# A change to a kernel

A Trainium2 kernel in raw Bass. Each change is traced through the code before it is run; then its result is given, and at the end why.

## The inputs

The reference program's inputs, by name, type and shape:

~~~text
x: float32 [8, 96, 64, 64]
L0_conv_in_proj_w: float32 [384, 96]
L0_conv_conv_w: float32 [192, 1, 4]
L0_conv_conv_b: float32 [192]
L0_conv_x_proj_w: float32 [38, 192]
L0_conv_dt_proj_w: float32 [192, 6]
L0_conv_dt_proj_b: float32 [192]
L0_conv_A_log: float32 [192, 16]
L0_conv_D: float32 [192]
L0_conv_out_proj_w: float32 [96, 192]
L0_conv_ln_gamma: float32 [96]
L0_conv_ln_beta: float32 [96]
L1_attn_Wqkv: float32 [96, 288]
L1_attn_bqkv: float32 [288]
L1_attn_Wff: float32 [96, 96]
L1_attn_bff: float32 [96]
L1_ffn_W1: float32 [384, 96]
L1_ffn_b1: float32 [384]
L1_ffn_W2: float32 [96, 384]
L1_ffn_b2: float32 [96]
~~~

## The kernel

This version passes the check below. Parts that the changes do not touch are left out, as marked.

~~~python
import numpy as np
import concourse.bass as bass
from concourse import mybir
from contextlib import ExitStack
B, C, L = 8, 96, 4096
INNER, STATE, TAPS, RANK = 192, 16, 4, 6
HEADS, HIDDEN = 6, 384
T = 512
CH = L // T
HALO = TAPS - 1
S = T + 1
LOW = 128
# ... lines 13 to 37 left out
NDA = 2
PAIRED = 2
OVER = 1
def build(nc, I, cols, out):
# ... lines 42 to 47 left out
    with ctx:
# ... lines 49 to 55 left out
        class Chunk:
            def __init__(self, first, batch, c):
                self.first, self.batch, self.c = first, batch, c
            def __add__(self, n):
                return Chunk(self.first, self.batch, self.c + n)
            def __sub__(self, n):
                return Chunk(self.first, self.batch, self.c - n)
        def known(k):
            return isinstance(k, int)
        def batch(k):
            return k // CH if known(k) else k.batch + k.c // CH
# ... lines 67 to 72 left out
        def inside(k):
            return 0 <= k <= LAST - CH - OVER
# ... lines 75 to 85 left out
            def at(self, k, n=None):
                return count(k, self.per, LEAD * self.per + (self.per if n is None else n))
        class ByBatch(Progress):
            def at(self, k, n=None):
                return batch(k) * self.per + (LEAD * self.per + (self.per if n is None else n))
        class Ahead(Progress):
            def at(self, k):
                return count(k, 1, LEAD + 1 - FIRST * CH)
# ... lines 94 to 116 left out
        ident, cen = idcen[:, 0, :], idcen[:, 1, :]
# ... lines 118 to 165 left out
        MT = sb("MT", [C + 1, 2, 2, C])
# ... lines 167 to 178 left out
        DA = [bank(f"DA{n}") for n in range(NDA)]
        Y, PB, G0, G1, G2, G3 = bank("Y"), bank("PB"), bank("G0"), bank("G1"), bank("G2"), bank("G3")
# ... lines 181 to 196 left out
        half_ln, half_dve = [sem("half_ln0"), sem("half_ln1")], [sem("half_dve0"), sem("half_dve1")]
# ... lines 198 to 225 left out
        post_dve = Progress("post_dve", 3)
        x1_sum, x1_done = Progress("x1_sum"), Progress("x1_done")
        fold_mm, fold_ev = ByBatch("fold_mm", 4), ByBatch("fold_ev", 4, early)
        f_apply, last_tokens = sem("f_apply"), sem("last_tokens")
        f_x2, f_cen, f_sq, f_var = (Progress(n, 1, inside) for n in ("f_x2", "f_cen", "f_sq", "f_var"))
        f_ln, f_rs, f_q8 = (Progress(n, 1, inside) for n in ("f_ln", "f_rs", "f_q8"))
# ... lines 232 to 237 left out
        by_dve = [gn_aggr, dl_done, dbu_d, scanned, gated, post_dve, f_q8, f_out, fold_ev]
        by_pe = [gn_mm, front_mm, back_mm, summed, skipped, post_mm, x1_sum, fold_mm, f_x2, f_cen, f_var, f_up, f_down]
# ... lines 240 to 247 left out
        PERS = (1, 2, 3, 4, 5, 6, 16, BLOCKS, 32)
        def iterations(eng, iteration, begin=-AHEAD, end=LAST + 1 + ON):
            for g in range(begin, end):
                iteration(g)
        def freed(progress, k, n=None):
            if not progress.exists(k):
                return False
            nc.tensor.wait_ge(progress.sem, progress.at(k, n))
            return True
        def steps_to(k, s):
# ... lines 258 to 263 stand in the diff
        def h16_of(m):
            return h16b if m in LEFT[1::2] else h16
        def rounded(m):
            return m - 2 if m in LEFT[1:] else m - 1
        def x1_of(m):
            if known(m) and m == LAST:
                return x1[:, :]
            return xt[:, m % XS, :] if early(m) else tx[:, place(m), :]
        def tokens_of(m):
            if known(m) and m == LAST:
                return th[:, :]
            return tn1[:, m % XS, :] if early(m) else tn[:, place(m), :]
# ... lines 276 to 293 left out
        def _(sp_eng):
# ... lines 295 to 304 left out
            def load_front(k):
# ... lines 306 to 309 left out
                sp_eng.dma_start(un[:, HALO - lo:HALO + T], I["x"][batch(k), :, t - lo:t + T]).then_inc(x_in, 16)
            def load_post(k):
# ... lines 312 to 316 left out
                sp_eng.dma_start(xq[0:C, :], I["x"][batch(k), :, t:t + T]).then_inc(xq_in, 16)
            def load_stats(k):
# ... lines 319 to 321 left out
                sp_eng.dma_start(xg[:, :], rows[batch(k)][:, t:t + GT]).then_inc(s_in, 16)
            def keep_x1(k):
                if not known(k) or k < LAST:
# ... lines 325 to 327 left out
                    sp_eng.dma_start(x1s[batch(k), :, t:t + T], x1).then_inc(x1_out, 16)
            def keep_th(k):
                if not known(k) or k < LAST:
                    sp_eng.wait_ge(post_dve.sem, post_dve.at(k, 2))
                    own_wait(sp_eng)
                    t = place(k) * T
                    sp_eng.dma_start(ths[batch(k), :, t:t + T], th[0:C, :]).then_inc(th_out, 16)
# ... lines 335 to 365 left out
            def spread(k, w, n, dst, landed):
# ... lines 367 to 371 left out
                if n == 0:
                    sp_eng.dma_start(dst[:, 0:QUAD, :], copies(lo_d[p, w], QUAD)).then_inc(landed[0], 16)
                else:
                    sp_eng.dma_start(dst[:, QUAD:QUADS, :], copies(hi_d[p, w], 2)).then_inc(landed[1], 16)
# ... lines 376 to 397 left out
            def load_x1(m):
# ... lines 399 to 403 left out
                sp_eng.dma_start(xt[:, m % XS, :], x1s[batch(m), :, t:t + T]).then_inc(x1_in, 16)
            def load_th(m):
                sp_eng.wait_ge(th_out, kept(m))
                sp_eng.wait_ge(f_x2.sem, f_x2.at(m - XS))
                own_wait(sp_eng)
                t = place(m) * T
                sp_eng.dma_start(tn1[0:C, m % XS, :], ths[batch(m), :, t:t + T]).then_inc(th_in, 16)
            def store(m):
# ... lines 412 to 414 left out
                sp_eng.dma_start(out[batch(m), :, t:t + T], xt[:, m % XS, :]).then_inc(o_out, 16)
# ... lines 416 to 484 left out
            for m in LEFT[OVER:]:
# ... lines 486 to 490 left out
                sp_eng.dma_start(out[batch(m), :, t:t + T], x1_of(m)).then_inc(o_out, 16)
            sp_eng.wait_ge(o_out, kept(LAST))
        @block.gpsimd
        def _(pool):
# ... lines 495 to 555 left out
                if there(g):
                    product(g, 1)
                    inputs(g, 5)
                    product(g, 2)
                    product(g, 4)
            iterations(pool, iteration)
            pool.wait_ge(hc_done.sem, hc_done.at(LAST))
            pool.wait_ge(summed.sem, summed.at(LAST, 4))
            nc.gpsimd.memset(tn[C:C + 1, 0:CH - 1, :], 1.0).then_inc(w_ready, 1)
            def late_result(m):
# ... lines 566 to 572 stand in the diff
            credit(nc.scalar, by_act)
            nc.scalar.preload_act_table_set(EXP_LN)
            act.wait_ge(w_in, 16)
            nc.scalar.activation(A[:, :], A[:, :], ACT.Exp).then_inc(w_act, 1)
            act.wait_ge(w_act, 1)
            nc.scalar.mul(A[:, :], A[:, :], -1.0).then_inc(w_act, 1)
            act.wait_ge(w_act, 2)
            act.wait_ge(w_dve, 7)
            def chunk_mean(k):
                act.wait_ge(s_in, count(k, 16, 16 - 16 * FIRST * CH))
# ... lines 583 to 592 left out
            def group_square(k, src, n):
# ... lines 594 to 596 left out
                else:
                    act.wait_ge(gn_act.sem, gn_act.at(k, 1))
                    nc.scalar.activation(gt[:, 1:2], gt[:, 0:1], ACT.Identity,
                                         bias=mv[:, batch(k) % FIRST, 1:2]).then_inc(gn_act.sem, 1)
# ... lines 601 to 663 left out
            def put_b(k, s):
# ... lines 665 to 672 left out
                nc.scalar.copy(PB[:, 0:n], Bs[:, h, w, 0:n]).then_inc(b_put.sem, steps_to(k, s))
            def put_c():
                act.wait_ge(c_in[1], count(LAST, 16, 16))
                act.wait_ge(dbu_d.sem, dbu_d.at(LAST))
                nc.scalar.copy(PB[:, :], Cs[:, 1, 1, :]).then_inc(last_c, 1)
            def decay(k, s, q):
# ... lines 679 to 683 left out
                nc.scalar.activation(DA[j % NDA][:, :], ds[:, i, :], ACT.Exp,
# ... lines 685 to 689 left out
            def inv_ln(k, n, src):
                act.wait_ge(post_mm.sem, post_mm.at(k, 2 + 2 * n))
                act.wait_ge(post_dve.sem, post_dve.at(k, 1) if n else post_dve.at(k - 1, 2))
# ... lines 693 to 704 left out
            def last_ln(n, h, src):
# ... lines 706 to 708 left out
                else:
                    act.wait_ge(post_dve.sem, post_dve.at(LAST - 1, 2))
                nc.scalar.activation(rs[:, HALVES[h]], src[0:C, HALVES[h]], ACT.Ln, bias=epsn[0:C, :])\
                    .then_inc(half_ln[h], 1)
            def last_std(n, h):
                act.wait_ge(half_ln[h], n + 1)
# ... lines 715 to 724 left out
            def square_x2(m, src):
                act.wait_ge(f_cen.sem, f_cen.at(m))
                act.wait_ge(f_var.sem, f_var.at(m - 1))
                nc.scalar.activation(fsq[:, :], src[0:C, :], ACT.Square).then_inc(f_sq.sem, 1)
            def inv_ln_x2(m, src):
                act.wait_ge(f_var.sem, f_var.at(m))
                act.wait_ge(f_q8.sem, f_q8.at(m - 1))
# ... lines 732 to 748 left out
            def result(m, src):
                act.wait_ge(f_x2.sem, f_x2.at(m))
                nc.scalar.copy(x1_of(m), src[0:C, :]).then_inc(f_out.sem, 1)
            def output(m, src):
                act.wait_ge(f_down.sem, f_down.at(m))
                used = f_x2 if m - 1 <= LAST - 12 else f_out
                before = m - 2 if m in LEFT[1:] else m - 1
                act.wait_ge(used.sem, used.at(before))
                nc.scalar.copy(y16_of(m)[:, :], src[0:C, :]).then_inc(f_y16.sem, 1)
            def output_bias(m):
                act.wait_ge(f_y16.sem, f_y16.at(m))
                nc.scalar.activation(y16[:, :], y16[:, :], ACT.Identity, bias=b2q[:, :]).then_inc(f_yb.sem, 1)
            def iteration(g):
# ... lines 762 to 768 left out
                if there(g + 1) and g > 0:
                    silu(g + 1, G3[:, :], G1[:, 0:H], G2[:, :], G1[:, H:T])
# ... lines 771 to 773 left out
                if inside(g - 12):
                    result(g - 12, G0)
                if place(g + 3) == 0 and later(g + 3):
                    group_square(g + 3, PB, 1)
# ... lines 778 to 781 left out
                if place(g + 3) == 0 and later(g + 3):
                    group_square(g + 3, PB, 2)
                if there(g):
                    decay(g, 1, 2)
                if there(g + 1):
                    state_rows(g + 1, G3)
                if there(g):
                    decay(g, 1, 3)
                if inside(g - 11):
                    output(g - 11, G1)
                if place(g + 3) == 0 and later(g + 3):
                    group_scale(g + 3, PB, 1)
                if there(g):
                    decay(g, 2, 0)
                if there(g + 1):
                    parts(g + 1, 0, G0)
                    parts(g + 1, 1, G3)
# ... lines 799 to 813 left out
                if there(g - 1):
                    inv_ln(g - 1, 0, G3)
# ... lines 816 to 837 left out
                if place(g + 3) == 0 and later(g + 3):
                    group_scale(g + 3, PB, 2)
                if inside(g - 11):
                    output_bias(g - 11)
# ... lines 842 to 853 left out
                if inside(g - 10):
                    hidden(g - 10, 1, G3)
# ... lines 856 to 872 left out
                if place(g + 3) == 0 and later(g + 3):
                    group_scale(g + 3, PB, 3)
# ... lines 875 to 880 left out
            def ending():
                k, m = LAST, LEFT[0] - 1
                inv_std(k - 1, 1)
                for h in range(2):
                    last_square(0, h, DA[h])
                token_copy(k - 1, G0)
                for h in range(2):
                    last_ln(0, h, (G3, Y)[h])
                for h in range(2):
                    last_std(0, h)
                output(m - 1, G1)
                output_bias(m - 1)
                for h in range(2):
                    last_square(1, h, DA[h])
                square_x2(m, G2)
                for h in range(2):
                    last_ln(1, h, (G3, Y)[h])
                for h in range(2):
                    last_std(1, h)
                inv_ln_x2(m, G0)
                inv_std_x2(m)
                hidden(m, 0, DA[0])
                hidden(m, 1, G3)
                hidden_bias(m, 0)
                hidden_bias(m, 1)
# ... lines 906 to 913 stand in the diff
                act.wait_ge(gn_act.sem, gn_act.at(0))
                nc.scalar.activation(un[:, HALO:], un[:, HALO:], ACT.Identity, bias=gsh[:, :],
                                     scale=gsc[:, :]).then_inc(normed.sem, 1)
                nc.scalar.preload_act_table_set(SILU)
                set_batch(0)
                for v, src in enumerate((G3, G1)):
                    act.wait_ge(front_mm.sem, front_mm.at(0, 1 + v))
                    last = nc.scalar.activation(u[:, 0, part(v)], src[:, 0:T - H * v], ACT.Silu, bias=cb[:, v:v + 1])
                    last.then_inc(silued.sem, 1)
                nc.scalar.preload_act_table_set(EXP_LN)
                act.wait_ge(w_rest, 16)
                state_rows(0, G0)
                for v in range(2):
                    act.wait_ge(front_mm.sem, front_mm.at(0, 3 + v))
                    nc.scalar.copy(z[:, 0, part(v)], DA[v][:, 0:T - H * v]).then_inc(z_kept, 1)
                norm(1)
                parts(0, 0, G3)
# ... lines 931 to 935 left out
                nc.scalar.preload_act_table_set(SILU)
                act.wait_ge(z_kept, 2)
                nc.scalar.activation(z[:, 0, :], z[:, 0, :], ACT.Silu).then_inc(silued.sem, 2)
                silu(1, G2[:, :], G1[:, 0:H], DA[0][:, :], DA[1][:, 0:H])
                act.wait_ge(w_ready, 1)
                put_b(0, 0)
                act.wait_ge(silued.sem, silued.at(1))
                decay(0, 0, 0)
            beginning()
            iterations(act, iteration, 0, LAST + 1)
# ... lines 946 to 951 stand in the diff
            inv_ln_x2(c1, LATE_VAR)
            hidden(c0, 0, LATE_UP[0])
            inv_std_x2(c1)
            square_x2(c2, LATE_CEN[c2 % 2])
            hidden(c0, 1, LATE_UP[1])
            hidden(c0, 2, LATE_UP[2])
            inv_ln_x2(c2, LATE_VAR)
            inv_std_x2(c2)
            square_x2(c3, LATE_CEN[c3 % 2])
            hidden(c1, 0, LATE_UP[0])
            hidden(c1, 1, LATE_UP[1])
            hidden(c1, 2, LATE_UP[2])
            inv_ln_x2(c3, LATE_VAR)
            inv_std_x2(c3)
            hidden(c2, 0, LATE_UP[0])
            square_x2(c4, LATE_CEN[c4 % 2])
            hidden(c2, 1, LATE_UP[1])
            hidden(c2, 2, LATE_UP[2])
            output(c0, LATE_DOWN)
            inv_ln_x2(c4, LATE_VAR)
            square_x2(c5, LATE_CEN[c5 % 2])
            hidden(c3, 0, LATE_UP[0])
            output(c1, LATE_DOWN)
            inv_std_x2(c4)
            hidden(c3, 1, LATE_UP[1])
            hidden(c3, 2, LATE_UP[2])
            inv_ln_x2(c5, LATE_VAR)
            output(c2, LATE_DOWN)
            hidden(c4, 0, LATE_UP[0])
            inv_std_x2(c5)
            square_x2(c6, LATE_CEN[c6 % 2])
            hidden(c4, 1, LATE_UP[1])
            hidden(c4, 2, LATE_UP[2])
            output(c3, LATE_DOWN)
            hidden(c5, 0, LATE_UP[0])
            inv_ln_x2(c6, LATE_VAR)
            square_x2(c7, LATE_CEN[c7 % 2])
            inv_std_x2(c6)
            hidden(c5, 1, LATE_UP[1])
            hidden(c5, 2, LATE_UP[2])
            inv_ln_x2(c7, LATE_VAR)
            output(c4, LATE_DOWN)
            inv_std_x2(c7)
            hidden(c6, 0, LATE_UP[0])
            hidden(c6, 1, LATE_UP[1])
            square_x2(c8, LATE_CEN[c8 % 2])
            hidden(c6, 2, LATE_UP[2])
            hidden(c7, 0, LATE_UP[0])
            output(c5, LATE_DOWN)
            inv_ln_x2(c8, LATE_VAR)
            hidden(c7, 1, LATE_UP[1])
            inv_std_x2(c8)
            hidden(c7, 2, LATE_UP[2])
            output(c6, LATE_DOWN)
            hidden(c8, 0, LATE_UP[0])
            hidden(c8, 1, LATE_UP[1])
            hidden(c8, 2, LATE_UP[2])
            output(c7, LATE_DOWN)
            output(c8, LATE_DOWN)
        @block.vector
        def _(dve):
# ... lines 1013 to 1058 left out
            wf = PB[0:C + 1, 0:2 * C].rearrange("p (v c) -> p v c", c=C)
# ... lines 1060 to 1062 left out
            def aggregate(k):
# ... lines 1064 to 1068 left out
                nc.vector.bn_aggr(mv[:, batch(k) % FIRST, :], bsa[:, :, :]).then_inc(gn_aggr.sem, 1)
            def inputs(k, s):
# ... lines 1071 to 1076 left out
                nc.vector.tensor_tensor(D[:, s % NDBU, :, 0:n], us[:, 0:QUAD, 0:n],
                                        PB[:, 0:n].unsqueeze(1).to_broadcast([128, QUAD, n]), ALU.mult)\
                    .then_inc(dbu_d.sem, steps_to(k, s))
            def scan(k, s, q):
# ... lines 1081 to 1091 left out
                nc.vector.tensor_tensor_scan(R[:, s, q, 1:S], DA[j % NDA][:, :], D[:, s % NDBU, q, :], before,
                                             ALU.mult, ALU.add).then_inc(scanned.sem, 1)
# ... lines 1094 to 1106 left out
            def gate(k, v):
                dve.wait_ge(summed.sem, summed.at(k, 4 + 2 * v))
                dve.wait_ge(post_mm.sem, post_mm.at(k - 1, 1))
                nc.vector.tensor_tensor(yv[:, part(v)], Y[:, 0:T - H * v], z[:, k % ZS, part(v)], ALU.mult).then_inc(gated.sem, 1)
            def scale_out(k, o):
                dve.wait_ge(post_act.sem, post_act.at(k, 2))
                nc.vector.scalar_tensor_tensor(out=o[0:C, :], in0=o[0:C, :], scalar=gam, in1=rs[:, :],
                                               op0=ALU.mult, op1=ALU.mult).then_inc(post_dve.sem, 1)
            def token_norm(k, o):
# ... lines 1116 to 1119 left out
                nc.vector.tensor_tensor(th[0:C, :], o[0:C, :], rs[:, :], ALU.mult).then_inc(post_dve.sem, 1)
# ... lines 1121 to 1124 left out
            def last_add_x(h, o):
                dve.wait_ge(half_dve[h], 1)
                dve.wait_ge(xq_in, count(LAST, 16, 16))
                nc.vector.scalar_tensor_tensor(out=x1[:, HALVES[h]], in0=o[0:C, HALVES[h]], scalar=bet, in1=x1[:, HALVES[h]],
                                               op0=ALU.add, op1=ALU.add).then_inc(half_dve[h], 1)
# ... lines 1130 to 1135 left out
            def gram(k, o):
                dve.wait_ge(post_mm.sem, post_mm.at(k, 6 if k < LAST else 1))
                dve.wait_ge(post_dve.sem, post_dve.at(k - 1))
                if place(k) == 0:
                    nc.vector.tensor_copy(G[:, :], o[0:C + 1, 0:C + 1]).then_inc(post_dve.sem, 1)
                else:
                    nc.vector.tensor_tensor(G[:, :], o[0:C + 1, 0:C + 1], G[:, :], ALU.add)\
                        .then_inc(post_dve.sem, 1)
            def fold(k, n, o):
                dve.wait_ge(fold_mm.sem, fold_mm.at(k, n))
                both = o[0:C + 1, 0:2 * C].rearrange("p (v c) -> p v c", c=C)
                if n == 1:
                    nc.vector.tensor_copy(ga[:, :], o[0:C + 1, 0:C]).then_inc(fold_ev.sem, 1)
                elif n == 2:
                    nc.vector.tensor_tensor(gk[:, :], o[0:C, 0:C], mask, ALU.mult).then_inc(fold_ev.sem, 1)
                elif n == 3:
                    nc.vector.tensor_copy(gp[0:C, :, :], both[0:C]).then_inc(fold_ev.sem, 1)
                else:
                    if there(k - CH - 1):
                        dve.wait_ge(f_x2.sem, f_x2.at(k - CH - 1))
                    nc.vector.tensor_copy(MT[:, batch(k) % 2, :, :], both).then_inc(fold_ev.sem, 1)
            def norm_x2(m, o):
# ... lines 1158 to 1160 left out
                nc.vector.tensor_tensor(q8[:, :], o[0:C, :], frs[:, :], ALU.mult, saturate=False).then_inc(f_q8.sem, 1)
            def result(m, o):
                dve.wait_ge(f_x2.sem, f_x2.at(m))
                dve.wait_ge(f_yb.sem, f_yb.at(m))
                nc.vector.tensor_tensor(x1_of(m), o[0:C, :], y16[:, :], ALU.add).then_inc(f_out.sem, 1)
            def iteration(g):
# ... lines 1167 to 1180 left out
                if place(g - 10) == 0 and early(g - 10):
                    fold(g - 10, 4, G1)
# ... lines 1183 to 1193 left out
                if there(g + 1):
                    delta(g + 1, *((G3, G0) if g < 0 else (G0, G3)))
# ... lines 1196 to 1204 left out
                if place(g - 9) == 0 and early(g - 9):
                    fold(g - 9, 1, G0)
# ... lines 1207 to 1213 left out
                if place(g - 9) == 0 and early(g - 9):
                    fold(g - 9, 2, G3)
                if there(g):
                    scan(g, 4, 1)
                    scan(g, 4, 2)
                    scan(g, 4, 3)
                    scan(g, 5, 0)
                    scan(g, 5, 1)
                if there(g + 1):
                    inputs(g + 1, 0)
                if place(g - 9) == 0 and early(g - 9):
                    fold(g - 9, 3, G2)
# ... lines 1226 to 1231 stand in the diff
                dve.wait_ge(last_c, 1)
                dve.wait_ge(scanned.sem, scanned.at(k))
                nc.vector.tensor_tensor(R[:, 5, 2:4, 0:T], R[:, 5, 2:4, 1:S],
                                        PB[:, :].unsqueeze(1).to_broadcast([128, 2, T]), ALU.mult).then_inc(last_product, 1)
                token_norm(k - 1, G0)
                result(m - 2, G2)
                gate(k, 1)
                for h in range(2):
# ... lines 1240 to 1245 stand in the diff
                for h in range(2):
# ... lines 1247 to 1256 stand in the diff
                nc.vector.tensor_copy(tT[:, 2 * h:2 * h + 2, 0:C], src[:, 2 * h * C:(2 * h + 2) * C].rearrange("p (a c) -> p a c", c=C))\
# ... lines 1258 to 1268 stand in the diff
                                        ALU.add).then_inc(f_hb.sem, 1)
            def late_hidden_round(m):
                dve.wait_ge(f_hb.sem, f_hb.at(m))
                dve.wait_ge(f_down.sem, f_down.at(m - 1))
                own_wait(nc.vector)
                nc.vector.tensor_scalar(h8[:, :, :], h16_of(m)[:, :, :], 0.0, None, ALU.max, saturate=False)\
                    .then_inc(f_h8.sem, 1)
            def late_round_part(m, n):
                dve.wait_ge(f_hb.sem, f_hb.at(m, n + 1))
                dve.wait_ge(f_down.sem, f_down.at(m - 1))
                nc.vector.tensor_scalar(h8[:, n, :], h16_of(m)[:, n, :], 0.0, None, ALU.max, saturate=False)\
                    .then_inc(late_h8, 1)
            def late_output_bias(m):
                y = y16_of(m)
                dve.wait_ge(f_y16.sem, f_y16.at(m))
                nc.vector.tensor_scalar(y[:, :], y[:, :], b2q[:, :], None, ALU.add).then_inc(f_yb.sem, 1)
                if m == LAST:
# ... lines 1286 to 1312 stand in the diff
            norm_x2(c4, LATE_CEN[c4 % 2])
            late_hidden_bias(c3, 0)
            late_hidden_bias(c3, 1)
            late_hidden_bias(c3, 2)
            late_hidden_round(c3)
# ... lines 1318 to 1331 stand in the diff
            late_hidden_round(c5)
            norm_x2(c7, LATE_CEN[c7 % 2])
            late_output_bias(c4)
            late_hidden_bias(c6, 0)
            late_hidden_bias(c6, 1)
            late_hidden_bias(c6, 2)
            late_hidden_bias(c7, 0)
            late_output_bias(c5)
            late_hidden_round(c6)
            late_hidden_bias(c7, 1)
            norm_x2(c8, LATE_CEN[c8 % 2])
            late_hidden_bias(c7, 2)
            late_hidden_round(c7)
            late_output_bias(c6)
            late_hidden_bias(c8, 0)
            late_hidden_bias(c8, 1)
            late_hidden_bias(c8, 2)
            late_round_part(c8, 0)
            late_round_part(c8, 1)
            late_round_part(c8, 2)
            late_output_bias(c7)
            late_output_bias(c8)
        @block.tensor
        def _(pe):
            mm = nc.tensor.matmul
            credit(nc.tensor, by_pe)
            def one(o, left, right):
                return mm(o, left, right, start=True, stop=True)
            def spin(n, o, left, right):
                for _ in range(n):
                    one(o[0:left.shape[1], 0:SPIN], left, right)
            ones = (tT[:, 0, 0:C], tT[:, :, :].rearrange("p a c -> p (a c)")[:, 0:SPIN])
            weights = (off_group, kept_w[:, 0:SPIN])
            def group_centre(k, o):
                pe.wait_ge(gn_aggr.sem, gn_aggr.at(k))
                mean = mv[:, batch(k) % FIRST, 0:1]
                one(o[:, 0:1], off_group, mean)
                one(o[0:C, 1:2], of_group, mean).then_inc(gn_mm.sem, 1)
            def group_var(k, o):
                pe.wait_ge(gn_act.sem, gn_act.at(k, 3))
                one(o[0:C, 0:1], of_group, gt[:, 1:2]).then_inc(gn_mm.sem, 1)
            pe.wait_ge(w_dve, 5)
            spin(8, Y, *ones)
# ... lines 1375 to 1377 left out
            spin(5, Y, *ones)
# ... lines 1379 to 1392 left out
            def z_proj(k, v, o, to=0):
                if v == 0:
                    last = one(o[:, :], wz[:, 0:LOW], un[:, HALO:])
                else:
                    for rows, cs in halves():
                        last = one(o[rows, to:to + H], wz[:, LOW:LOW + HIGH], un[:, HALO + cs.start:HALO + cs.stop])
# ... lines 1399 to 1406 left out
            def dt_proj(k, v, o):
                if k == 0 and v == 0:
                    spin(2, Y, *ones)
                pe.wait_ge(st_done.sem, st_done.at(k))
                if v == 0:
                    last = one(o[:, :], dtw[:, 0:LOW], st[:, :])
                else:
                    for rows, cs in halves():
                        last = one(o[rows, 0:H], dtw[:, LOW:LOW + HIGH], st[:, cs])
                last.then_inc(back_mm.sem, 1)
            def sum_states(k, s):
# ... lines 1418 to 1422 left out
                for q in range(QUAD):
                    if s in LOWS:
                        last = mm(Y[32 * q:32 * q + 32, :], sumsel, R[:, s, q, 0:T], start=s == 0, stop=s == 3)
                        continue
                    for rows, cs in halves():
                        at = rows.start + 32 * (q % 2)
                        last = mm(Y[at:at + 32, 0:H], sumsel, R[:, s, q, cs], start=False, stop=s == 5 and q > 1)
                last.then_inc(summed.sem, 1)
            def add_skip(k, v):
                if v:
                    pe.wait_ge(gated.sem, gated.at(k, 1))
                if v == 0:
                    mm(Y[:, :], wd[:, 0, :], u[:, place(k) % 2, part(0)], start=False, stop=False)
                    return
                for rows, cs in halves():
                    last = mm(Y[rows, 0:H], wd[rows, 1, rows], u[rows, place(k) % 2, part(1)], start=True, stop=False)
# ... lines 1439 to 1450 left out
            def last_variance(n, h, o):
                pe.wait_ge(half_act[h], 3 if n else 1)
                one(o[0:C, HALVES[h]], avg, sq[:, HALVES[h]]).then_inc(half_mm[h], 1)
            def last_centre(h, o):
                pe.wait_ge(half_dve[h], 2)
                one(o[0:C, HALVES[h]], cen, x1[:, HALVES[h]]).then_inc(half_mm[h], 1)
# ... lines 1457 to 1461 left out
            def variance(k, n, o):
                pe.wait_ge(post_act.sem, post_act.at(k, 3 if n else 1))
                one(o[0:C, :], avg, sq[:, :]).then_inc(post_mm.sem, 1)
            def add_x(k, o):
                pe.wait_ge(post_dve.sem, post_dve.at(k, 1))
                pe.wait_ge(xq_in, count(k, 16, 16))
                mm(o[0:C, :], idbet, xq[:, :], start=False, stop=True, skip_group_check=True).then_inc(x1_sum.sem, 1)
            def centre(k, o):
                pe.wait_ge(x1_done.sem, x1_done.at(k))
                one(o[0:C, :], cen, x1[:, :]).then_inc(post_mm.sem, 1)
            def to_tokens(k, o):
                pe.wait_ge(post_dve.sem, post_dve.at(k, 2))
# ... lines 1474 to 1484 left out
            def fold(k, n, o):
                both = o[0:C + 1, 0:2 * C].rearrange("p (v c) -> p v c", c=C)
                if n == 1:
                    pe.wait_ge(post_dve.sem, post_dve.at(k + CH - 1, 3 if k + CH - 1 < LAST else 1))
                else:
                    pe.wait_ge(fold_ev.sem, fold_ev.at(k, n - 1))
                if n == 1:
                    last = one(o[0:C + 1, 0:C], G[:, :], wkv[:, 0:C])
                elif n == 2:
                    last = one(o[0:C, 0:C], wkv[:, C:2 * C], ga[:, :])
                elif n == 3:
                    last = one(both[0:C], gk[:, :], wfc[:, :, :])
                else:
                    last = one(both, wqT, gp[:, :, :])
                last.then_inc(fold_mm.sem, 1)
            def landed(m):
                if early(m):
                    pe.wait_ge(th_in, kept(m))
                    pe.wait_ge(x1_in, kept(m))
                elif m < LAST:
                    pe.wait_ge(late_t, 16 if place(m) < FIRST_LATE else 32)
                    pe.wait_ge(late_x, 16 if place(m) < FIRST_LATE else 32)
                    pe.wait_ge(w_ready, 2)
                else:
                    for h in range(2):
                        pe.wait_ge(half_dve[h], 3)
                        pe.wait_ge(half_mm[h], 3)
# ... lines 1512 to 1514 left out
            def centre_tokens(m, o):
                if place(m) == 0:
                    pe.wait_ge(fold_ev.sem, fold_ev.at(m))
                landed(m)
                mm(o[0:C, :], MT[:, batch(m) % 2, 1, :], tokens_of(m), start=True, stop=False)
            def centre_x1(m, o):
                mm(o[0:C, :], cen, x1_of(m), start=False, stop=True).then_inc(f_cen.sem, 1)
            def x2_sum(m, o):
                x2_tokens(m, o)
                x2_x1(m, o)
            def x2_plain(m, o):
                mm(o[0:C, :], ident, x1_of(m), start=False, stop=False)
            def x2_feed(m, o):
                pe.wait_ge(f_yb.sem, f_yb.at(m))
                mm(o[0:C, :], id16[:, :], y16[:, :], start=False, stop=True).then_inc(f_x2.sem, 1)
            def x2_tokens(m, o):
                landed(m)
                mm(o[0:C, :], MT[:, batch(m) % 2, 0, :], tokens_of(m), start=True, stop=False)
            def x2_x1(m, o):
                mm(o[0:C, :], ident, x1_of(m), start=False, stop=True).then_inc(f_x2.sem, 1)
            def variance_x2(m, o):
                pe.wait_ge(f_sq.sem, f_sq.at(m))
                one(o[0:C, :], avg, fsq[:, :]).then_inc(f_var.sem, 1)
            def up(m, n, o):
                pe.wait_ge(f_q8.sem, f_q8.at(m))
                own_wait(nc.tensor)
                one(o[:, :], w1q[:, 128 * n:128 * n + 128], q8[:, :]).then_inc(f_up.sem, 1)
            def down(m, o):
                pe.wait_ge(f_h8.sem, f_h8.at(m))
                own_wait(nc.tensor)
                for n in range(3):
                    last = mm(o[0:C, :], w2q[:, n, :], h8[:, n, :], start=(n == 0), stop=(n == 2))
                last.then_inc(f_down.sem, 1)
            def iteration(g):
# ... lines 1549 to 1552 left out
                if 0 < g < 12:
                    (freed(post_dve, g - 2, 2) or (place(g - 10) == 0 and freed(fold_ev, g - 10, 1))
                     or freed(f_ln, g - 11) or freed(dl_done, g))
                    spin(2, G0, *weights)
                if inside(g - 12):
                    (freed(post_dve, g - 2, 2) or (place(g - 10) == 0 and freed(fold_ev, g - 10, 1))
                     or freed(f_ln, g - 11) or freed(dl_done, g))
                    x2_tokens(g - 12, G0)
# ... lines 1561 to 1568 left out
                if place(g - 10) == 0 and early(g - 10):
                    freed(silued, g + 1)
                    fold(g - 10, 4, G1)
# ... lines 1572 to 1578 left out
                if place(g + 3) == 0 and later(g + 3):
                    pe.wait_ge(dbu_d.sem, dbu_d.at(g, BY_DVE[1]))
                    group_centre(g + 3, PB)
                if there(g + 1):
                    if g == 0:
                        freed(dl_done, 0)
                    x_proj(g + 1, G3)
# ... lines 1586 to 1588 left out
                if inside(g - 11):
                    ((place(g - 10) == 0 and freed(fold_ev, g - 10, 4)) or freed(silued, g + 1))
                    down(g - 11, G1)
                if place(g + 3) == 0 and later(g + 3):
                    group_var(g + 3, PB)
# ... lines 1594 to 1596 left out
                if there(g + 1):
                    (freed(f_out, g - 12) or freed(post_dve, g - 2, 2)
# ... lines 1599 to 1602 left out
                    dt_proj(g + 1, 1, G3)
# ... lines 1604 to 1607 left out
                if 0 < g < 10:
                    (freed(post_dve, g - 2) or freed(post_act, g - 2, 5) or freed(silued, g + 1, 3))
                    spin(2, G2, *weights)
                if inside(g - 10):
                    (freed(post_dve, g - 2) or freed(post_act, g - 2, 5) or freed(silued, g + 1, 3))
# ... lines 1613 to 1617 left out
                if there(g - 1):
                    freed(dl_done, g + 1)
                    variance(g - 1, 0, G3)
# ... lines 1621 to 1629 left out
                if place(g - 9) == 0 and early(g - 9):
                    (freed(f_ln, g - 10) or freed(dl_done, g + 1))
                    fold(g - 9, 1, G0)
# ... lines 1633 to 1642 left out
                if 0 < g < 10:
                    (freed(f_q8, g - 10) or freed(post_dve, g - 2) or freed(post_act, g - 2, 5)
                     or freed(silued, g + 1, 3))
                    spin(1, G2, *weights)
                if inside(g - 10):
                    (freed(f_q8, g - 10) or freed(post_dve, g - 2) or freed(post_act, g - 2, 5)
                     or freed(silued, g + 1, 3))
                    up(g - 10, 0, G2)
                if place(g - 9) == 0 and early(g - 9):
                    (freed(post_ln, g - 1, 1) or freed(dl_done, g + 1))
                    fold(g - 9, 2, G3)
# ... lines 1654 to 1656 left out
                if 0 < g < 10:
                    ((place(g - 9) == 0 and freed(fold_ev, g - 9, 2)) or freed(post_ln, g - 1, 1)
                     or freed(dl_done, g + 1))
                    spin(1, G3, *weights)
                if inside(g - 10):
                    ((place(g - 9) == 0 and freed(fold_ev, g - 9, 2)) or freed(post_ln, g - 1, 1)
                     or freed(dl_done, g + 1))
                    up(g - 10, 1, G3)
                if there(g - 1):
                    (freed(f_h16, g - 10, 1) or freed(f_q8, g - 10) or freed(post_dve, g - 2)
                     or freed(post_act, g - 2, 5) or freed(silued, g + 1, 3))
                    variance(g - 1, 1, G2)
                if there(g + 2):
                    (freed(f_h16, g - 10, 2) or (place(g - 9) == 0 and freed(fold_ev, g - 9, 2))
                     or freed(post_ln, g - 1, 1) or freed(dl_done, g + 1))
                    conv(g + 2, 0, G3, (0, 1))
                if 0 < g < 10:
                    (freed(post_ln, g - 1, 2) or freed(f_h16, g - 10, 1) or freed(f_q8, g - 10)
                     or freed(post_dve, g - 2) or freed(post_act, g - 2, 5) or freed(silued, g + 1, 3))
                    spin(1, G2, *weights)
                if inside(g - 10):
                    (freed(post_ln, g - 1, 2) or freed(f_h16, g - 10, 1) or freed(f_q8, g - 10)
                     or freed(post_dve, g - 2) or freed(post_act, g - 2, 5) or freed(silued, g + 1, 3))
# ... lines 1680 to 1682 left out
                if place(g - 9) == 0 and early(g - 9):
                    (freed(f_h16, g - 10, 3) or freed(post_ln, g - 1, 2) or freed(f_h16, g - 10, 1)
                     or freed(f_q8, g - 10) or freed(post_dve, g - 2) or freed(post_act, g - 2, 5)
                     or freed(silued, g + 1, 3))
                    fold(g - 9, 3, G2)
                if there(g + 2):
                    conv(g + 2, 0, G3, (2, 3))
                if there(g):
                    sum_states(g, 2)
                    sum_states(g, 3)
                if there(g + 2):
                    ((place(g - 9) == 0 and freed(fold_ev, g - 9, 3)) or freed(f_h16, g - 10, 3)
# ... lines 1695 to 1700 stand in the diff
                x2_sum(m - 2, G2)
                add_skip(k, 1)
                sum_states(k, 4)
                sum_states(k, 5)
                pe.wait_ge(scanned.sem, scanned.at(k))
                for h in range(2):
                    last_proj_low(h, DA[h])
                for h in range(2):
                    last_proj_high(h, DA[h])
                to_tokens(k - 1, G0)
                pe.wait_ge(f_h16.sem, f_h16.at(m - 1, 2))
                for h in range(2):
# ... lines 1713 to 1718 stand in the diff
                    last_centre(h, DA[h])
                centre_x1(m, G2)
                pe.wait_ge(f_y16.sem, f_y16.at(m - 1))
# ... lines 1722 to 1727 stand in the diff
                gram(k, G1)
                up(m, 0, DA[0])
                pe.wait_ge(half_ln[0], 2)
                up(m, 1, G3)
# ... lines 1732 to 1746 stand in the diff
                z_proj(0, 0, DA[0])
                z_proj(0, 1, DA[1])
                pe.wait_ge(w_rest, 16)
                x_proj(0, G0)
                dt_proj(0, 0, G3)
                dt_proj(0, 1, G0)
                one(PB[0:C + 1, 0:2 * C].rearrange("p (v c) -> p v c", c=C), wfT, idcen).then_inc(w_fold, 1)
                conv(1, 1, G1)
                pe.wait_ge(z_kept, 2)
                z_proj(1, 1, DA[1])
                conv(1, 0, G2)
                z_proj(1, 0, DA[0])
# ... lines 1759 to 1774 stand in the diff
            def late_up(m, n):
                pe.wait_ge(f_h16.sem, f_h16.at(m - 1, n + 1))
                up(m, n, LATE_UP[n])
            def late_down(m):
                pe.wait_ge(f_y16.sem, f_y16.at(m - 1))
                down(m, LATE_DOWN)
            def late_down_part(m, n):
                pe.wait_ge(f_y16.sem, f_y16.at(m - 1))
                pe.wait_ge(late_h8, n + 1)
                part = mm(LATE_DOWN[0:C, :], w2q[:, n, :], h8[:, n, :], start=(n == 0), stop=(n == 2))
                if n == 2:
# ... lines 1786 to 1816 stand in the diff
            late_up(c3, 0)
            late_up(c3, 1)
# ... lines 1819 to 1825 stand in the diff
            late_up(c4, 1)
            late_up(c4, 2)
            late_down(c3)
            late_variance(c6)
# ... lines 1830 to 1836 stand in the diff
            late_up(c6, 0)
            late_centre(c8)
            late_up(c6, 1)
            late_up(c6, 2)
            late_down(c5)
            late_up(c7, 0)
            late_variance(c8)
            late_up(c7, 1)
            late_up(c7, 2)
            late_down(c6)
            late_up(c8, 0)
            late_up(c8, 1)
            late_up(c8, 2)
            late_down(c7)
            late_down_part(c8, 0)
            late_down_part(c8, 1)
            late_down_part(c8, 2)
# ... lines 1854 to 1929 left out
        whole, where, at = np.zeros((128, width), np.float32), {}, 0
# ... lines 1931 to 1951 left out
~~~

## The check

Each version is built for the chip and then run in the instruction-level simulator with its race detector on. The run must end, and the outputs must be finite and agree with the reference within bounds. A version can fail by a data race, a semaphore race, a deadlock, NaN or inf, wrong values, a read of memory that it has not written, or a refusal by the build. The simulator fills memory that was never written with NaN and refuses most reads of bytes that still belong to an earlier tile.

## Change 1, to the kernel above

~~~diff
--- before.py
+++ after.py
@@ -258,6 +258,7 @@
             return 2 if known(k) and k == 0 and s == 3 else 1
         HALVES = [slice(0, H), slice(H, T)]
         LEFT = list(range(LAST + 1 - CH - OVER, LAST + 1))
+        APPLIED = [LEFT[0] - 2, LEFT[0] - 1] + LEFT
         LATE_CEN, LATE_VAR, LATE_UP, LATE_APPLY, LATE_DOWN = (G0, G1), G2, (DA[0], DA[1], Y), PB, G3
         def y16_of(m):
             return y16b if m in LEFT[0::2] else y16
@@ -566,7 +567,7 @@
                 pool.wait_ge(f_yb.sem, f_yb.at(m))
                 pool.wait_ge(f_x2.sem, f_x2.at(m))
                 nc.gpsimd.tensor_tensor(x1_of(m), y16_of(m)[:, :], x1_of(m), ALU.add).then_inc(f_out.sem, 1)
-            for m in LEFT[:-1]:
+            for m in APPLIED[:-1]:
                 late_result(m)
         @block.scalar
         def _(act):
@@ -906,8 +907,6 @@
                 hidden(m, 2, G0)
                 hidden_bias(m, 2)
                 hidden_round(m)
-                output(m, G3)
-                output_bias(m)
             def beginning():
                 nc.scalar.copy(un[:, 0:HALO], zero[0:C, 0:HALO])
                 act.wait_ge(x_in, 16)
@@ -946,6 +945,8 @@
             ending()
             c0, c1, c2, c3, c4, c5, c6, c7, c8 = LEFT
             square_x2(c0, LATE_CEN[c0 % 2])
+            output(c0 - 1, LATE_DOWN)
+            output_bias(c0 - 1)
             inv_ln_x2(c0, LATE_VAR)
             square_x2(c1, LATE_CEN[c1 % 2])
             inv_std_x2(c0)
@@ -1226,6 +1227,9 @@
                 if there(g):
                     scan(g, 5, 2)
                     scan(g, 5, 3)
+            def late_x2(m, o):
+                dve.wait_ge(f_apply, m - APPLIED[0] + 1)
+                nc.vector.tensor_tensor(x1_of(m), o[0:C, :], x1_of(m), ALU.add).then_inc(f_x2.sem, 1)
             def ending():
                 k, m = LAST, LEFT[0] - 1
                 gate(k, 0)
@@ -1240,6 +1244,7 @@
                     last_scale(h, DA[h])
                 for h in range(2):
                     last_add_x(h, DA[h])
+                late_x2(m - 1, PB)
                 for h in range(2):
                     last_norm(h, DA[h])
                 gram(k - 1, PB)
@@ -1247,10 +1252,12 @@
                     last_copy(h, DA[h])
                 norm_x2(m, G2)
                 gram(k, G1)
-                for n in range(1, 5):
-                    fold(LEFT[OVER], n, DA[1])
-                    if n == 3:
-                        result(m - 1, PB)
+                fold(LEFT[OVER], 1, DA[1])
+                late_x2(m, Y)
+                fold(LEFT[OVER], 2, DA[1])
+                fold(LEFT[OVER], 3, DA[1])
+                late_x2(m + 1, LATE_APPLY)
+                fold(LEFT[OVER], 4, DA[1])
             def last_copy(h, src):
                 dve.wait_ge(half_mm[h], 5)
                 dve.wait_ge(post_mm.sem, post_mm.at(LAST - 1, 6))
@@ -1258,11 +1265,6 @@
                     .then_inc(last_tokens, 1)
             iterations(dve, iteration, end=LAST + 1)
             ending()
-            def late_x2(m):
-                dve.wait_ge(f_apply, m - LEFT[0] + 1)
-                nc.vector.tensor_tensor(x1_of(m), LATE_APPLY[0:C, :], x1_of(m), ALU.add).then_inc(f_x2.sem, 1)
-                if m == LEFT[0]:
-                    result(m - 1, Y)
             def late_hidden_bias(m, n):
                 dve.wait_ge(f_h16.sem, f_h16.at(m, n + 1))
                 nc.vector.tensor_scalar(h16_of(m)[:, n, :], h16_of(m)[:, n, :], b1q[:, n:n + 1], None,
@@ -1286,27 +1288,26 @@
                     dve.wait_ge(f_yb.sem, f_yb.at(m))
                     nc.vector.tensor_tensor(x1_of(m), y[:, :], x1_of(m), ALU.add).then_inc(last_out, 1)
             c0, c1, c2, c3, c4, c5, c6, c7, c8 = LEFT
-            late_x2(c0)
-            late_x2(c1)
-            late_x2(c2)
+            late_x2(c1, LATE_APPLY)
+            late_x2(c2, LATE_APPLY)
             norm_x2(c0, LATE_CEN[c0 % 2])
-            late_x2(c3)
+            late_x2(c3, LATE_APPLY)
             late_hidden_bias(c0, 0)
             norm_x2(c1, LATE_CEN[c1 % 2])
             late_hidden_bias(c0, 1)
-            late_x2(c4)
+            late_x2(c4, LATE_APPLY)
             late_hidden_bias(c0, 2)
             norm_x2(c2, LATE_CEN[c2 % 2])
             late_hidden_bias(c1, 0)
             late_hidden_bias(c1, 1)
-            late_x2(c5)
+            late_x2(c5, LATE_APPLY)
             late_hidden_round(c0)
             norm_x2(c3, LATE_CEN[c3 % 2])
             late_hidden_bias(c1, 2)
             late_hidden_bias(c2, 0)
             late_hidden_round(c1)
             late_output_bias(c0)
-            late_x2(c6)
+            late_x2(c6, LATE_APPLY)
             late_hidden_bias(c2, 1)
             late_hidden_bias(c2, 2)
             late_hidden_round(c2)
@@ -1318,14 +1319,14 @@
             late_output_bias(c1)
             late_output_bias(c2)
             norm_x2(c5, LATE_CEN[c5 % 2])
-            late_x2(c7)
+            late_x2(c7, LATE_APPLY)
             late_hidden_bias(c4, 0)
             late_hidden_bias(c4, 1)
             late_hidden_bias(c4, 2)
             late_hidden_bias(c5, 0)
             late_hidden_round(c4)
             norm_x2(c6, LATE_CEN[c6 % 2])
-            late_x2(c8)
+            late_x2(c8, LATE_APPLY)
             late_hidden_bias(c5, 1)
             late_hidden_bias(c5, 2)
             late_output_bias(c3)
@@ -1695,6 +1696,14 @@
                      or freed(post_ln, g - 1, 2) or freed(f_h16, g - 10, 1) or freed(f_q8, g - 10)
                      or freed(post_dve, g - 2) or freed(post_act, g - 2, 5))
                     z_proj(g + 2, 0, G2)
+            def late_apply(m, o):
+                landed(m)
+                pe.wait_ge(f_x2.sem, f_x2.at(m - 1))
+                one(o[0:C, :], MT[:, batch(m) % 2, 0, :], tokens_of(m)).then_inc(f_apply, 1)
+            def late_centre(m):
+                pe.wait_ge(f_x2.sem, f_x2.at(m))
+                pe.wait_ge(f_q8.sem, f_q8.at(m - 2))
+                one(LATE_CEN[m % 2][0:C, :], cen, x1_of(m)).then_inc(f_cen.sem, 1)
             def ending():
                 k, m = LAST, LEFT[0] - 1
                 pe.wait_ge(f_h16.sem, f_h16.at(m - 1, 3))
@@ -1713,6 +1722,7 @@
                     last_variance(0, h, (G3, Y)[h])
                 pe.wait_ge(x1_done.sem, x1_done.at(k - 1))
                 down(m - 1, G1)
+                late_apply(m - 1, PB)
                 pe.wait_ge(f_out.sem, f_out.at(m - 2))
                 centre_tokens(m, G2)
                 for h in range(2):
@@ -1722,6 +1732,7 @@
                 for h in range(2):
                     last_variance(1, h, (G3, Y)[h])
                 variance_x2(m, G0)
+                pe.wait_ge(f_x2.sem, f_x2.at(m - 1))
                 gram(k - 1, PB)
                 for h in range(2):
                     last_to_tokens(h, DA[h])
@@ -1732,15 +1743,15 @@
                 pe.wait_ge(f_ln.sem, f_ln.at(m))
                 up(m, 2, G0)
                 fold(LEFT[OVER], 1, DA[1])
+                pe.wait_ge(half_ln[1], 2)
+                late_apply(m, Y)
+                fold(LEFT[OVER], 2, DA[1])
                 pe.wait_ge(post_dve.sem, post_dve.at(k - 1))
-                x2_tokens(m - 1, PB)
-                fold(LEFT[OVER], 2, DA[1])
-                x2_x1(m - 1, PB)
+                late_apply(m + 1, LATE_APPLY)
                 fold(LEFT[OVER], 3, DA[1])
-                pe.wait_ge(half_ln[1], 2)
-                x2_tokens(m, Y)
                 fold(LEFT[OVER], 4, DA[1])
-                x2_x1(m, Y)
+                pe.wait_ge(post_dve.sem, post_dve.at(k, 1))
+                late_centre(m + 1)
             def beginning():
                 conv(0, 0, G3)
                 conv(0, 1, G1)
@@ -1759,16 +1770,6 @@
             beginning()
             iterations(pe, iteration, 0, LAST + 1)
             ending()
-            def late_apply(m):
-                landed(m)
-                pe.wait_ge(f_x2.sem, f_x2.at(m - 1))
-                one(LATE_APPLY[0:C, :], MT[:, batch(m) % 2, 0, :], tokens_of(m)).then_inc(f_apply, 1)
-                if m == LEFT[0]:
-                    down(m - 1, G3)
-            def late_centre(m):
-                pe.wait_ge(f_x2.sem, f_x2.at(m))
-                pe.wait_ge(f_q8.sem, f_q8.at(m - 2))
-                one(LATE_CEN[m % 2][0:C, :], cen, x1_of(m)).then_inc(f_cen.sem, 1)
             def late_variance(m):
                 pe.wait_ge(f_ln.sem, f_ln.at(m - 1))
                 variance_x2(m, LATE_VAR)
@@ -1786,31 +1787,30 @@
                     part.then_inc(f_down.sem, 1)
             pe.wait_ge(fold_ev.sem, fold_ev.at(LAST))
             c0, c1, c2, c3, c4, c5, c6, c7, c8 = LEFT
-            late_apply(c0)
-            late_centre(c0)
-            late_apply(c1)
+            late_apply(c1, LATE_APPLY)
+            down(c0 - 1, LATE_DOWN)
             late_variance(c0)
             late_centre(c1)
-            late_apply(c2)
+            late_apply(c2, LATE_APPLY)
             late_variance(c1)
-            late_apply(c3)
+            late_apply(c3, LATE_APPLY)
             late_up(c0, 0)
             late_up(c0, 1)
             late_centre(c2)
             late_up(c0, 2)
-            late_apply(c4)
+            late_apply(c4, LATE_APPLY)
             late_variance(c2)
             late_up(c1, 0)
             late_up(c1, 1)
             late_centre(c3)
             late_up(c1, 2)
-            late_apply(c5)
+            late_apply(c5, LATE_APPLY)
             late_variance(c3)
             late_up(c2, 0)
             late_up(c2, 1)
             late_centre(c4)
             late_up(c2, 2)
-            late_apply(c6)
+            late_apply(c6, LATE_APPLY)
             late_down(c0)
             late_variance(c4)
             late_centre(c5)
@@ -1819,7 +1819,7 @@
             late_down(c1)
             late_variance(c5)
             late_up(c3, 2)
-            late_apply(c7)
+            late_apply(c7, LATE_APPLY)
             late_down(c2)
             late_up(c4, 0)
             late_centre(c6)
@@ -1830,7 +1830,7 @@
             late_up(c5, 0)
             late_up(c5, 1)
             late_centre(c7)
-            late_apply(c8)
+            late_apply(c8, LATE_APPLY)
             late_up(c5, 2)
             late_variance(c7)
             late_down(c4)
~~~

### Trace

1. Hunks, in order.
 - Shared: `APPLIED` is added. With B=8, CH=8, LAST=63: `LEFT` = 55..63, `APPLIED` = 53..63.
 - Pool: `late_result` runs for 53..62 (SBUF `x1_of`, y16, `f_out`).
 - ACT: `output(54)`/`output_bias(54)` move from `ending` to after `square_x2(c0)`, bank G3 as before.
 - DVE: `late_x2(m, o)` moves up, takes a bank and counts `f_apply` from 53. It is called for 53 (PB), 54 (Y), 55 (PB) in `ending`. Both `result` calls for 53 and 54 go, and folds are unrolled on DA[1].
 - PE: `late_apply(m, o)` and `late_centre` move up. 53 goes to PB, 54 to Y, 55 to PB, then `late_centre(55)` to G1. There is a new wait on `f_x2.at(53)` before `gram(k-1, PB)`, `down(54)` goes to LATE_DOWN=G3, and the rest pass LATE_APPLY=PB.

2. `f_apply` counts. PE increments in order 53, 54, 55, 56 ... 63. `late_x2` waits `m - APPLIED[0] + 1`: 1, 2, 3, 4, ..., 11. Each call in the DVE list matches one PE call in the same order, so the counts agree.

3. Arithmetic of 53 and 54. Formerly PSUM held MT·tokens + x1, and DVE added y16. Now `late_x2` makes x1 + MT·tokens in place and Pool adds `y16_of(m)`. Neither 53 nor 54 is in `LEFT[0::2]`, so both use `y16`, which `output` and `output_bias` wrote. The sum is the same.

4. Does the in-place write of x1 spoil a centre still to be read? `centre_x1(54, G2)` is issued on PE before `late_apply(54, Y)`, whose increment frees `late_x2(54)`. The Trainium skill, on TensorE, says matmuls start and complete in program order, so the read is over. Tile 53 was centred in the last iteration (`up(g - 10)` at g=63 is 53), also earlier on PE. For 55, `late_centre` wants the updated x1, and it waits `f_x2.at(m)`.

5. PB at `late_apply(53, PB)`: can DVE still be reading the C rows there? The product carrying `last_product` reads PB, and after it DVE issues `token_norm(k - 1, G0)`, incrementing post_dve. PE runs `to_tokens(k-1, G0)` first, with `pe.wait_ge(post_dve.sem, post_dve.at(k, 2))` for k-1. DVE is strict FIFO, so the product has finished. ACT's `put_c` copy precedes that through `last_c`.

6. PB next. `gram(62, PB)` on PE comes after `pe.wait_ge(f_x2.sem, f_x2.at(m - 1))`, that is `late_x2(53)` done reading. `late_apply(55, PB)` follows `post_dve.at(k - 1)`, the DVE gram of 62, which reads PB. `late_apply(56)` waits `f_x2.at(55)`, and so on by one. Every reuse has its wait.

7. Y at `late_apply(54)`. `last_variance(0/1, 1, Y)` wrote it and ACT `last_ln(1, 1, Y)` read it, giving half_ln[1]=2. PE now waits `half_ln[1], 2` just before. The next writer is `late_up(55, 2)`, which waits `f_q8.at(55)`. DVE's `norm_x2(55)` stands after `late_x2(54)`, so that read is covered.

8. G1 for `late_centre(55)`, 55%2=1. Earlier content: down(53), read by `output(53)`, then `gram(63, G1)`. PE waits `f_y16.at(m - 1)` before the gram and `post_dve.at(k, 1)` before the centre. DVE's gram(63) raises that count. Closed.

9. G3 and G0. `down(54, G3)` waits `f_h8.at(54)`, and ACT has done `hidden(54, 1, G3)` and `hidden(54, 2, G0)` before the rounding. `late_centre(56)` into G0 is issued after this down, so it is safe too. G3 is next written by `late_down(55)`, behind `f_y16.at(54)`.

10. The y16 buffer. `output(54)`: m-1=53 exceeds LAST-12=51, so it waits `f_out.at(53)`. That comes from Pool `late_result(53)` after its read of y16. `output(56)` has before=54, `f_out.at(54)`, again Pool. `output(55)` writes y16b.

11. Semaphores with two writers. `f_out`: DVE up to 52, then Pool. Could Pool's 53 satisfy PE's wait at 52 early? Pool waits `f_x2.at(53)`, incremented by DVE's `late_x2(53)`, issued after `result(52)` on the FIFO engine. `f_x2`: PE up to 52, then DVE, where `late_apply(53)` waits `f_x2.at(52)`. Increments stay ordered.

12. Deadlock, in `ending`. DVE blocks at `late_x2(53)` after both `last_add_x`. PE reaches `late_apply(53)` before `last_centre`, and its printed waits there (x1_done(62), down(53)'s f_h8(53)) already stood before `down(53)`. Then `last_centre` needs half_dve=2, already given.
 Fold stretch. PE: fold1, apply54, fold2, apply55 (needs f_x2(54)), fold3, fold4, centre55. DVE: fold1, x2(54), fold2, fold3, x2(55), fold4. `late_x2(54)` needs only apply54, apply55 needs it, fold2 on DVE needs PE's fold2 issued before apply55, fold3 needs fold_ev 2. It advances.

13. Deadlock, across ACT. `square_x2(55)` needs f_cen(55), issued on PE before `late_apply(56)` and `down(54)`. `output(54)` needs f_down(54) and f_out(53). Pool gets the latter from f_yb(53), which ACT gave in `ending` at `output_bias(m - 1)`. Then `inv_ln_x2(55)` needs `late_variance(55)`, which PE reaches after the down. DVE: `late_x2(56)` and `late_x2(57)` precede `norm_x2(55)`. PE's `late_apply(57)` needs only late_variance(55) and late_centre(56) with f_q8(54). No cycle.

14. `landed(55)` is now asked earlier, between folds. The SP order and `load_x1` lines are left out. `load_th` waits `f_x2.at(m - XS)`. As before, down(54) follows landed(55), so a load of 55 that needed f_out(54) would have stuck already. f_out(53) no longer comes from DVE but does not depend on 55.

15. Legality and names. Pool touches only SBUF. `late_x2` has one PSUM input. `late_apply` has start and stop on a whole bank. `landed` is defined before `ending`, and `APPLIED` before Pool. MT slot 0 (batch 6) serves 53..55 while fold 4 fills slot 1 for batch 7, behind f_x2(47); `fold_ev.at(LAST)` guards 56.

16. Weighing: no fault found. The riskiest new access is `late_apply(53, PB)` over the C rows, closed by the `post_dve.at(k, 2)` wait in `to_tokens`. What remains open is the unprinted SP ordering. The forecast is that the check passes.

Verdict before the run: it passes the check (chance of passing: 84 in 100).

### Result

The version passed the check. It also gave the right result on a Trainium2 chip.

## Why change 1 passed

A near version deadlocked:

~~~text
DeadlockException: Deadlock detected!
simulate(): machine quiescent with 7 timeline(s) still parked — deadlock:
  Core 0: PE is stuck at I-31705 (EventSemaphore, just before kernel.py:1360): post_dve (Sem181) is 196 and must be >= 198. Everything found on this core that adds to it has run; DVE I-22737 (TensorTensor, kernel.py:1143) is the last in program order.
  Core 0: DVE is stuck at I-22752 (TensorTensor, kernel.py:1232): f_apply (Sem186) is 3 and must be >= 4. PE I-31712 (Matmult, kernel.py:1360) would add 1, but comes 4 instructions after I-31705, where PE is stuck; 7 more instructions would add to it.
[cut]
~~~

From that version to this one:

~~~diff
--- before.py
+++ after.py
@@ -1751,5 +1751,5 @@
                 fold(LEFT[OVER], 3, DA[1])
                 fold(LEFT[OVER], 4, DA[1])
-                pe.wait_ge(post_dve.sem, post_dve.at(k))
+                pe.wait_ge(post_dve.sem, post_dve.at(k, 1))
                 late_centre(m + 1)
             def beginning():
~~~

The tightest place is G1. `gram(k, G1)` writes it on TensorE, VectorE's `gram(k, G1)` reads it, and `late_centre(m + 1)` writes it again for tile 55. A wait between must cover that read, and none may ask for more than VectorE gives. Chunk `LAST` adds to `post_dve` once, by `gram`: its scaling and tokens go through `half_dve`, and `fold` already asks `3 if k + CH - 1 < LAST else 1`. So `post_dve.at(k, 1)` is exactly the gram's increment.

The near version waited for `post_dve.at(k)`, three steps. Its message gives 196 reached and 198 wanted, two short, with VectorE's gram the last adder: at three per chunk, 63·3 + LEAD·3 + 1 = 196 means LEAD = 2, and 198 is the third step. TensorE then never issues `late_apply(c1, LATE_APPLY)`, so VectorE parks in `late_x2(c1, LATE_APPLY)`, which wants 56 − 53 + 1 = 4 from `f_apply` and has 3.

The deciding rule comes from the code and the message: a wait on the last chunk may not exceed the increments that chunk makes. The run shows the deadlock with the larger count. Dropping the wait was not run; no race on G1 is expected from it, since TensorE's `fold(LEFT[OVER], 1, DA[1])`, earlier on its queue, already waits for the same count: 56 + 8 − 1 is `LAST`, so it asks `post_dve.at(LAST, 1)`.

The trace in hindsight. Step 8 decided it, naming `post_dve.at(k, 1)` and VectorE's gram of 63, though neither it nor step 12 counted that chunk 63 adds only one.
Step 11 is false in "`f_out`: DVE up to 52": ScalarE's `result(g - 12, G0)` adds it up to tile 51, and of the printed calls VectorE's makes only tile 52. The order it claims still holds.
Step 12's list of TensorE's waits up to `late_apply(53)` is incomplete: that call itself adds `landed(53)` and `f_x2.at(52)`, and `x2_sum(m - 2, G2)`, earlier on TensorE's queue, gives the second.
Step 13 is false in "needs only late_variance(55) and late_centre(56)": `landed(57)` is waited for as well, and `down(54)` with `f_h8.at(54)` stands ahead on the queue.
Step 14 rested on unprinted load lines, and step 4 on unprinted centring in the iteration. The pass settles the load order for the simulator, and the correct chip result agrees.

To carry over. When a moved PSUM write gets a new wait on a per-chunk counter, count the increments the last chunk really makes, since a peeled last chunk may make fewer than the others and a full-chunk wait then never ends.
